# A change to a kernel

A Trainium2 kernel in Tile for eight cores. Each change is traced through the code before it is run; then its result is given, and at the end why.

## The inputs

From the reference program:

~~~python
kernel_name = 'mk_seq_preln_d2_jaxref_r8_7814f9'
~~~

The reference program's inputs, by name, type and shape, before any split over the cores:

~~~text
L0_attn_x: bfloat16 [8, 512, 128]
L0_attn_w: bfloat16 [384, 128]
L0_attn_w_out: bfloat16 [128, 128]
L0_ffn_router_w: bfloat16 [8, 128]
L0_ffn_w1: bfloat16 [8, 128, 512]
L0_ffn_b1: bfloat16 [8, 512]
L0_ffn_w2: bfloat16 [8, 512, 128]
L0_ffn_b2: bfloat16 [8, 128]
L1_attn_w_attn: bfloat16 [128, 144]
L1_attn_w_proj: bfloat16 [128, 128]
L1_ffn_w_freq_real: bfloat16 [128, 128]
L1_ffn_w_freq_imag: bfloat16 [128, 128]
L1_ffn_bias: bfloat16 [128]
~~~

## The kernel

This version passes the check below.

~~~python
import numpy as np
import ml_dtypes
import concourse.bass as bass
from concourse import mybir
F32 = mybir.dt.float32
BF = mybir.dt.bfloat16
ALU = mybir.AluOpType
ACT = mybir.ActivationFunctionType
AX = mybir.AxisListType
SCALE = float(1.0 / np.sqrt(8.0))
CAP = 129
def input_shard_spec():
    return {"L0_attn_x": (("core_a", "core_b", "hbm"), None, None)}
def _consts():
    n = 128
    i = np.arange(n)
    ident = np.eye(n)
    tri = (i[:, None] <= i[None, :]).astype(np.float64)
    ones = np.ones((n, n))
    blk = (i[:, None] // 8 == i[None, :] // 8).astype(np.float64)
    blk16 = (i[:, None] // 16 == i[None, :] // 16).astype(np.float64)
    ang = 2 * np.pi * ((i[:, None] * i[None, :]) % n) / n
    c, s = np.cos(ang), np.sin(ang)
    tri64 = np.zeros((n, n))
    tri64[:, :64] = (i[:, None] % 64 <= np.arange(64)[None, :])
    cen = np.eye(n) - 1.0 / n
    return np.concatenate([ident, tri, ones, blk, blk16, c, s, -s, tri64, cen], axis=1).astype(ml_dtypes.bfloat16)
def _fconsts():
    p = np.arange(128)
    hm = ((p[:, None] // 8) % 4 == np.arange(4)[None, :]).astype(np.float32)
    kk = ((p % 16) + 1).astype(np.float32)[:, None]
    iota9 = np.broadcast_to(np.arange(-1, 8, dtype=np.float32)[None, :], (128, 9))
    m16 = (np.arange(32)[None, :] // 16 == (p[:, None] % 32) // 16).astype(np.float32)
    selc = ((p[:, None] // 16 == np.arange(8)[None, :]) & (p[:, None] % 16 == 0)).astype(np.float32)
    mh = np.full((128, 4), -0.5, np.float32)
    return np.concatenate([hm, kk, selc, mh, np.eye(128, dtype=np.float32), np.ones((128, 128), np.float32), iota9, m16, -mh], axis=1).astype(np.float32)
def kernel(tc, ins, outs):
    nc = tc.nc
    out = outs[0]
    V, S, P, G = nc.vector, nc.scalar, nc.tensor, nc.gpsimd
    cdram = nc.inline_tensor(_consts(), name="cbf")
    fdram = nc.inline_tensor(_fconsts(), name="cf32")
    S.preload_act_table_set("natural_log_exp_and_others")
    with tc.sbuf_pool(name="c", bufs=1) as cp, tc.sbuf_pool(name="w", bufs=2) as wp, \
            tc.psum_pool(name="ps", bufs=1) as pp:
        xb = cp.tile([128, 4, 128], BF, name="xb")
        xv = ins["L0_attn_x"][:, :, :].rearrange("b (c p) d -> p (b c) d", p=128)
        nc.sync.dma_start(out=xb[:, 0:2, :], in_=xv[:, 0:2, :])
        nc.scalar.dma_start(out=xb[:, 2:4, :], in_=xv[:, 2:4, :])
        cs = cp.tile([128, 10 * 128], BF, name="cs")
        nc.sync.dma_start(out=cs[:], in_=cdram[:, :])
        w0 = cp.tile([128, 3, 128], BF, name="w0")
        nc.scalar.dma_start(out=w0[:], in_=ins["L0_attn_w"][:, :].rearrange("(k p) d -> p k d", p=128))
        cf = cp.tile([128, 318], F32, name="cf")
        nc.sync.dma_start(out=cf[:], in_=fdram[:, :])
        wout = cp.tile([128, 128], BF, name="wout")
        nc.sync.dma_start(out=wout[:], in_=ins["L0_attn_w_out"][:, :])
        rw = cp.tile([8, 128], BF, name="rw")
        nc.sync.dma_start(out=rw[:], in_=ins["L0_ffn_router_w"][:, :])
        W1r = [cp.tile([128, 4, 512], BF, name=f"w1r{g}") for g in range(2)]
        W1b = [cp.tile([128, 4, 512], BF, name=f"w1b{g}") for g in range(2)]
        W1 = [cp.tile([128, 4, 512], BF, name=f"w1_{g}") for g in range(2)]
        W2 = [cp.tile([128, 4, 4, 128], BF, name=f"w2_{g}") for g in range(2)]
        w1d = ins["L0_ffn_w1"]
        wat = cp.tile([128, 144], BF, name="wat")
        nc.sync.dma_start(out=wat[:], in_=ins["L1_attn_w_attn"][:, :])
        wpr = cp.tile([128, 128], BF, name="wpr")
        nc.sync.dma_start(out=wpr[:], in_=ins["L1_attn_w_proj"][:, :])
        wfr = cp.tile([128, 2, 128], BF, name="wfr")
        nc.sync.dma_start(out=wfr[:, 0, :], in_=ins["L1_ffn_w_freq_real"][:, :])
        nc.sync.dma_start(out=wfr[:, 1, :], in_=ins["L1_ffn_w_freq_imag"][:, :])
        fb = cp.tile([128, 128], BF, name="fb")
        nc.sync.dma_start(out=fb[:], in_=ins["L1_ffn_bias"].rearrange("(o d) -> o d", o=1).to_broadcast([128, 128]))
        for g in range(2):
            es = slice(4 * g, 4 * g + 4)
            nc.sync.dma_start(out=W1r[g][:], in_=w1d[es, :, :].rearrange("e d h -> d e h"))
            nc.sync.dma_start(out=W1b[g][:], in_=w1d[es, 127, :][None, :, :].to_broadcast([128, 4, 512]))
            nc.sync.dma_start(out=W1[g][127:128, :, :], in_=ins["L0_ffn_b1"][es, :][None, :, :])
        for g in range(2):
            es = slice(4 * g, 4 * g + 4)
            nc.sync.dma_start(out=W2[g][:], in_=ins["L0_ffn_w2"][es, :, :].rearrange("e (p k) d -> p e k d", k=4))
        b2 = cp.tile([32, 4, 128], BF, name="b2")
        G.memset(b2[:], 0.0)
        for c in range(4):
            nc.sync.dma_start(out=b2[8 * c:8 * c + 8, c, :], in_=ins["L0_ffn_b2"][:, :])
        ident, tri, ones, blk, blk16, Cc, Sc, Sn, tri64, cen = (cs[:, 128 * i:128 * i + 128] for i in range(10))
        tri64 = tri64[:, 0:64]
        hm = cf[:, 0:4]
        kk = cf[:, 4:5]
        selc = cf[:, 5:13]
        mh = cf[:, 13:17]
        idf = cf[:, 17:145]
        onesf = cf[:, 145:273]
        iota9 = cf[:, 273:282]
        m16 = cf[:, 282:314]
        ph = cf[:, 314:315]
        def mm(shape=(128, 512), dt=F32):
            return pp.tile(list(shape), dt, name="mm", tag="ch", bufs=3)
        def wt(shape=(128, 512)):
            return pp.tile(list(shape), F32, name="wt", tag="w", bufs=1)
        def unit(shape=(128, 2, 4, 128)):
            return pp.tile(list(shape), F32, name="u", tag="u", bufs=2)
        def sm(shape, dt=F32, name="t", bufs=4):
            return wp.tile(list(shape), dt, name=name, tag=name, bufs=bufs)
        xn1 = cp.tile([128, 4, 128], BF, name="xn1")
        xn2 = cp.tile([128, 4, 128], BF, name="xn2")
        G.memset(xn2[:, :, 127:128], 1.0)
        xnT = cp.tile([128, 4, 128], BF, name="xnT")
        kTx = cp.tile([128, 4, 128], BF, name="kTx")
        kTm = [cp.tile([128, 4, 128], BF, name=f"kTm{i}") for i in range(4)]
        Kt = cp.tile([128, 4, 128], BF, name="Kt")
        Vt = cp.tile([128, 4, 128], BF, name="Vt")
        qsT = cp.tile([128, 4, 128], BF, name="qsT")
        x1 = cp.tile([128, 4, 128], F32, name="x1")
        x2 = cp.tile([128, 4, 128], F32, name="x2")
        xn2T = cp.tile([128, 4, 128], BF, name="xn2T")
        sc = cp.tile([128, 4, 8], F32, name="sc")
        Va = cp.tile([128, 4, 9], BF, name="Va")
        G.memset(Va[:], 1.0)
        def stats(srcs):
            k = len(srcs)
            mv = sm([128, k, 2], name=f"mv{k}")
            for i, s in enumerate(srcs):
                st = sm([128, 6], name="st")
                V.bn_stats(out=st[:], in_=s)
                V.bn_aggr(out=mv[:, i, :], in_=st[:])
            return mv
        def ln(srcs, dsts, n=128, mv=None):
            k = len(srcs)
            mv = mv or stats(srcs)
            ve = sm([128, k], name=f"ve{k}")
            V.tensor_scalar(out=ve[:, :, None], in0=mv[:, :, 1:2], scalar1=1e-5, scalar2=None, op0=ALU.add)
            rs = sm([128, k], name=f"rs{k}")
            G.tensor_tensor(out=rs[:], in0=ve[:], in1=mh[:, 0:k], op=ALU.pow)
            for i, (s, d) in enumerate(zip(srcs, dsts or [])):
                V.tensor_scalar(out=d[:, 0:n], in0=s[:, 0:n], scalar1=mv[:, i, 0:1], scalar2=rs[:, i:i + 1], op0=ALU.subtract, op1=ALU.mult)
            return mv, ve, rs
        def transp(srcs, dst, eng):
            t = mm((128, 4, 128), BF)
            for i, s in enumerate(srcs):
                P.transpose(t[:, i, :], s, ident)
            (S.copy if eng is S else V.tensor_copy)(out=dst, in_=t[:, 0:len(srcs), :])
        wT = cp.tile([128, 3, 128], BF, name="wT")
        transp([w0[:, k, :] for k in range(3)], wT[:], S)
        rq = cp.tile([128, 4, 16], F32, name="rq")
        HF = [dict(hf=h, c2=slice(2 * h, 2 * h + 2), cc=[2 * h, 2 * h + 1]) for h in range(2)]
        def p1_ln(H):
            ln([xb[:, c, :] for c in H["cc"]], [xn1[:, c, :] for c in H["cc"]])
        def p1_proj(H):
            c2 = H["c2"]
            transp([xn1[:, c, :] for c in H["cc"]], xnT[:, c2, :], S)
            m = mm()
            P.matmul(m[:, 0:256], lhsT=wT[:, 1, :], rhs=xnT[:, c2, :].rearrange("p a b -> p (a b)"), start=True, stop=True)
            u = H["u"] = unit((128, 2, 512))
            for i, c in enumerate(H["cc"]):
                P.matmul(u[:, i, 0:384], lhsT=xnT[:, c, :], rhs=wT[:].rearrange("p a b -> p (a b)"), start=True, stop=True)
            S.activation(out=kTx[:, c2, :].rearrange("p a b -> p (a b)"), in_=m[:, 0:256], func=ACT.Exp, scale=SCALE)
        def p1_soft(H):
            c2, u = H["c2"], H["u"]
            ke = sm([128, 2, 128], BF, name="ke", bufs=2)
            S.activation(out=ke[:], in_=u[:, :, 128:256], func=ACT.Exp, scale=SCALE)
            q3 = u[:, :, 0:128].rearrange("p c (h l) -> p c h l", l=8)
            qm = sm([128, 2, 16], name="qm", bufs=2)
            V.tensor_reduce(out=qm[:], in_=q3, axis=AX.X, op=ALU.max)
            qe = H["qe"] = sm([128, 2, 16, 8], name="qe", bufs=2)
            V.tensor_tensor(out=qe[:], in0=q3, in1=qm[:, :, :, None].to_broadcast([128, 2, 16, 8]), op=ALU.subtract)
            V.tensor_scalar(out=Kt[:, c2, :], in0=ke[:], scalar1=1e-6, scalar2=None, op0=ALU.add)
            S.activation(out=qe[:], in_=qe[:], func=ACT.Exp, scale=SCALE)
            S.copy(out=Vt[:, c2, :], in_=u[:, :, 256:384])
        def p1_norm(H):
            c2, qe = H["c2"], H["qe"]
            kn = mm()
            for i, c in enumerate(H["cc"]):
                for c3 in range(c + 1):
                    P.matmul(kn[:, i * 128:(i + 1) * 128], lhsT=(tri if c3 == c else ones), rhs=Kt[:, c3, :], start=(c3 == 0), stop=(c3 == c))
            lk = H["lk"] = sm([128, 256], name="lk", bufs=2)
            S.activation(out=lk[:], in_=kn[:, 0:256], func=ACT.Ln)
            S.activation(out=lk[:], in_=lk[:], func=ACT.Exp, scale=-1.0)
            for i in range(4):
                V.tensor_scalar(out=kTm[i][:, c2, :], in0=kTx[:, c2, :], scalar1=1e-6, scalar2=hm[:, i:i + 1], op0=ALU.add, op1=ALU.mult)
            qs = sm([128, 2, 128], BF, name="qs", bufs=2)
            V.tensor_tensor(out=qs[:].rearrange("p a b -> p (a b)"), in0=qe[:].rearrange("p c h l -> p (c h l)"), in1=lk[:], op=ALU.mult)
            transp([qs[:, i, :] for i in range(2)], qsT[:, c2, :], S)
            qsum = sm([128, 2, 16], name="qsum", bufs=2)
            V.tensor_reduce(out=qsum[:], in_=qe[:], axis=AX.X, op=ALU.add)
            V.reciprocal(out=rq[:, c2, :], in_=qsum[:])
        for st in (p1_ln, p1_proj, p1_soft, p1_norm):
            for H in HF:
                st(H)
        lk = HF[1]["lk"]
        dum = cp.tile([1, 2], F32, name="dum")
        rwd = cp.tile([8, 128], F32, name="rwd")
        rwh = cp.tile([8, 2, 128], BF, name="rwh")
        rw127 = cp.tile([8, 1], F32, name="rw127")
        G.tensor_copy(out=rw127[:], in_=rw[:, 127:128])
        G.tensor_scalar(out=rwd[:], in0=rw[:], scalar1=rw127[:, 0:1], scalar2=None, op0=ALU.subtract)
        G.tensor_copy(out=rwh[:, 0, :], in_=rwd[:])
        G.tensor_tensor(out=rwh[:, 1, :], in0=rwd[:], in1=rwh[:, 0, :], op=ALU.subtract)
        t = mm((128, 4, 128), BF)
        rwT = cp.tile([128, 2, 8], BF, name="rwT")
        for i in range(2):
            P.transpose(t[:, i, 0:8], rwh[:, i, :], ident[0:8, 0:8])
        V.tensor_copy(out=rwT[:], in_=t[:, 0:2, 0:8])
        for e in range(8):
            G.tensor_tensor(out=W1[e // 4][0:127, e % 4, :], in0=W1r[e // 4][0:127, e % 4, :], in1=W1b[e // 4][0:127, e % 4, :], op=ALU.subtract)
        def l0_units(H):
            H["A"] = []
            for c in H["cc"]:
                A = wp.tile([128, 4, 4, 128], BF, name="A", tag="A", bufs=5)
                H["A"].append(A)
                for g in range(2):
                    u = unit()
                    for i in range(4):
                        for jj in range(2):
                            j = 2 * g + jj
                            P.matmul(u[:, jj, i, :], lhsT=kTm[i][32 * j:32 * j + 32, c, :], rhs=qsT[32 * j:32 * j + 32, c, :], start=True, stop=True)
                    uf = u[:].rearrange("p j i t -> p (j i) t")
                    af = A[:, 2 * g:2 * g + 2, :, :].rearrange("p j i t -> p (j i) t")
                    tm = tri[:, None, :].to_broadcast([128, 8, 128])
                    if g == 0 and c == H["cc"][0]:
                        V.tensor_tensor(out=af, in0=uf, in1=tm, op=ALU.mult)
                    else:
                        S.copy(out=af, in_=uf)
                        if H["hf"] == 0:
                            V.tensor_tensor(out=af, in0=af, in1=tm, op=ALU.mult)
                        else:
                            G.affine_select(out=af, in_=af, pattern=[[0, 8], [1, 128]], compare_op=ALU.is_ge, fill=0.0, base=0, channel_multiplier=-1)
        def l0_out(H):
            hf, c2 = H["hf"], H["c2"]
            st = wt((128, 4, 128))
            n0 = 0 if hf else 1
            for k in range(n0, 2):
                c = 2 * hf + k
                for c3 in range(c):
                    P.matmul(st[:, k, :], lhsT=Kt[:, c3, :], rhs=Vt[:, c3, :], start=(c3 == 0), stop=(c3 == c - 1))
            Sb = sm([128, 2, 128], BF, name="Sb", bufs=2)
            V.tensor_tensor(out=Sb[:, n0:, :], in0=st[:, n0:2, :], in1=blk[:, None, :].to_broadcast([128, 2 - n0, 128]), op=ALU.mult)
            y = wt((128, 2, 128))
            first = True
            for ci in range(2):
                c = 2 * hf + ci
                if ci >= n0:
                    P.matmul(y[:, ci, :], lhsT=qsT[:, c, :], rhs=Sb[:, ci, :], start=first, stop=False, skip_group_check=True)
                    first = False
                for h in range(16):
                    P.matmul(y[:, ci, 8 * h:8 * h + 8], lhsT=H["A"][ci][:, h // 4, h % 4, :], rhs=Vt[:, c, 8 * h:8 * h + 8], start=first, stop=(h == 15), skip_group_check=True)
                    first = False
            yb = sm([128, 2, 128], BF, name="yb2", bufs=2)
            V.tensor_tensor(out=yb[:].rearrange("p c (h l) -> p c h l", l=8), in0=y[:].rearrange("p c (h l) -> p c h l", l=8), in1=rq[:, c2, :, None].to_broadcast([128, 2, 16, 8]), op=ALU.mult)
            yT = sm([128, 2, 128], BF, name="yT2", bufs=2)
            transp([yb[:, 0, :], yb[:, 1, :]], yT[:], V if hf else S)
            m = mm((128, 2, 128))
            for ci in range(2):
                P.matmul(m[:, ci, :], lhsT=ident, rhs=xb[:, 2 * hf + ci, :], start=(ci == 0), stop=False, skip_group_check=True)
            for ci in range(2):
                P.matmul(m[:, ci, :], lhsT=yT[:, ci, :], rhs=wout[:], start=False, stop=True, skip_group_check=True)
            H["mv"] = stats([m[:, ci, :] for ci in range(2)])
            S.copy(out=x1[:, c2, :], in_=m[:])
        scr = cp.tile([128, 4, 8, 16], F32, name="scr")
        def router(H):
            hf, c2, cc_ = H['hf'], H['c2'], H['cc']
            ln([x1[:, c, :] for c in cc_], [xn2[:, c, :] for c in cc_], n=127, mv=H['mv'])
            transp([xn2[:, c, :] for c in cc_], xn2T[:, c2, :], V if hf else S)
        def router_b(H):
            hf, c2, cc_ = H['hf'], H['c2'], H['cc']
            m = mm()
            for i, c in enumerate(cc_):
                for k in range(2):
                    P.matmul(m[:, 8 * i:8 * i + 8], lhsT=xn2T[:, c, :], rhs=rwT[:, k, :], start=(k == 0), stop=(k == 1))
            lg = m[:, 0:16].rearrange("p (c e) -> p c e", e=8)
            rm = sm([128, 2], name="rm")
            V.tensor_reduce(out=rm[:], in_=lg, axis=AX.X, op=ALU.max)
            z = sm([128, 2, 8], name="z")
            V.tensor_tensor(out=z[:], in0=lg, in1=rm[:, :, None].to_broadcast([128, 2, 8]), op=ALU.subtract)
            S.activation(out=z[:], in_=z[:], func=ACT.Tanh, scale=0.5)
            dn = sm([128, 2, 8], name="dn")
            V.tensor_scalar(out=dn[:], in0=z[:], scalar1=-1.0, scalar2=1.0, op0=ALU.mult, op1=ALU.add)
            V.reciprocal(out=dn[:], in_=dn[:])
            V.scalar_tensor_tensor(out=z[:], in0=z[:], scalar=1.0, in1=dn[:], op0=ALU.add, op1=ALU.mult)
            V.tensor_reduce(out=rm[:], in_=z[:], axis=AX.X, op=ALU.add)
            V.reciprocal(out=rm[:], in_=rm[:])
            V.tensor_tensor(out=sc[:, c2, :], in0=z[:], in1=rm[:, :, None].to_broadcast([128, 2, 8]), op=ALU.mult)
            H['scr'] = V.tensor_copy(out=scr[:, c2, :, :], in_=sc[:, c2, :, None].to_broadcast([128, 2, 8, 16]))
        def router_c(H):
            hf, c2, cc_ = H['hf'], H['c2'], H['cc']
            for c in cc_:
                P.transpose(pT[:, c * 128:(c + 1) * 128], scr[:, c, :, :].rearrange("p e k -> p (e k)"), idf)
            with tc.issue_after(HF[1]['scr'].ins):
                V.tensor_copy(out=pr[:, hf * 256:hf * 256 + 256], in_=pT[:, hf * 256:hf * 256 + 256])
        wkr = cp.tile([128, 16, 8], BF, name="wkr")
        G.tensor_copy(out=wkr[:], in_=wat[:, None, 128:136].to_broadcast([128, 16, 8]))
        hmb = cp.tile([128, 4, 128], BF, name="hmb")
        G.tensor_copy(out=hmb[:], in_=hm[:, :, None].to_broadcast([128, 4, 128]))
        AT = cp.tile([128, 128], BF, name="AT")
        BT = cp.tile([128, 128], BF, name="BT")
        Mf = cp.tile([128, 128], BF, name="Mf")
        m = mm()
        P.matmul(m[:, 0:128], lhsT=wfr[:, 0, :], rhs=Cc, start=True, stop=False)
        P.matmul(m[:, 0:128], lhsT=wfr[:, 1, :], rhs=Sc, start=False, stop=True)
        S.mul(AT[:], m[:, 0:128], 1.0 / 128)
        m = mm()
        P.matmul(m[:, 0:128], lhsT=wfr[:, 1, :], rhs=Cc, start=True, stop=False)
        P.matmul(m[:, 0:128], lhsT=wfr[:, 0, :], rhs=Sn, start=False, stop=True)
        S.mul(BT[:], m[:, 0:128], 1.0 / 128)
        m = mm()
        P.matmul(m[:, 0:128], lhsT=AT[:], rhs=Cc, start=True, stop=False)
        P.matmul(m[:, 0:128], lhsT=BT[:], rhs=Sn, start=False, stop=True)
        S.copy(out=Mf[:], in_=m[:, 0:128])
        Mc = cp.tile([128, 128], BF, name="Mc")
        m = mm()
        P.matmul(m[:, 0:128], lhsT=cen, rhs=Mf[:], start=True, stop=True)
        S.copy(out=Mc[:], in_=m[:, 0:128])
        wpT = cp.tile([128, 1, 128], BF, name="wpT")
        transp([wpr[:]], wpT[:], S)
        WP = cp.tile([128, 2, 128], BF, name="WP")
        G.tensor_copy(out=WP[:, 0, :], in_=wpr[:])
        m = mm()
        P.matmul(m[:, 0:128], lhsT=wpT[:, 0, :], rhs=Mc[:], start=True, stop=True)
        S.copy(out=WP[:, 1, :], in_=m[:, 0:128])
        l0_units(HF[0])
        l0_out(HF[0])
        l0_units(HF[1])
        S.activation(out=dum[:, 0:1], in_=HF[1]['A'][1][0:1, 2, 0, 0:1], func=ACT.Gelu)
        l0_out(HF[1])
        pr = cp.tile([128, 512], F32, name="pr")
        pT = wt()
        hT = [[cp.tile([128, 4, 256], BF, name=f"hT{e}_{hf}") for hf in range(2)] for e in range(8)]
        def gelu(hf, pre={}, post={}):
            xr = xn2T[:, 2 * hf:2 * hf + 2, :].rearrange("p a b -> p (a b)")
            for e in range(8):
                for f in pre.get(e, []):
                    f()
                u = unit((128, 4, 256))
                w1e = W1[e // 4][:, e % 4, :].rearrange("d (p k) -> d k p", k=4)
                for k in range(4):
                    P.matmul(u[:, k, :], lhsT=w1e[:, k, :], rhs=xr, start=True, stop=True)
                S.activation(out=hT[e][hf][:], in_=u[:], func=ACT.Gelu)
                for f in post.get(e, []):
                    f()
        tk = pT
        CH = [None] * 4
        def moe_mm(c, gs=(0, 1), lazy=False):
            us = [(mm if c == 0 or (c, g) in ((1, 0), (2, 0)) else wt)((128, 4, 128))[:] if g in gs else None for g in range(2)]
            def one(g, e, k):
                P.matmul(us[g][:, e, :], lhsT=hT[4 * g + e][c // 2][:, k, (c % 2) * 128:(c % 2) * 128 + 128], rhs=W2[g][:, e, k, :], start=(k == 0), stop=(k == 3))
            todo = [(g, e, k) for g in gs for e in range(4) for k in range(4)]
            if lazy:
                return us, [lambda a=a: one(*a) for a in todo]
            for a in todo:
                one(*a)
            return us
        us0, q0 = [None, None], None
        def fill0(g):
            u_, q = moe_mm(0, (g,), lazy=True)
            us0[g] = u_[g]
            return q
        qa = [lambda a=a: P.matmul(us0[0][:, a // 4, :], lhsT=hT[a // 4][0][:, a % 4, 0:128], rhs=W2[0][:, a // 4, a % 4, :], start=(a % 4 == 0), stop=(a % 4 == 3)) for a in range(16)]
        qa.insert(0, lambda: fill0(0))
        H0, H1 = HF
        with tc.manual_schedule(engines={mybir.EngineType.PE}):
            router(H0)
            router_b(H0)
            gelu(0, {}, {1: [lambda: router(H1)], 2: [lambda: router_b(H1)], 4: [lambda: router_c(H0)],
                         5: qa[0:5], 6: qa[5:9] + [lambda: router_c(H1)], 7: qa[9:17]})
        junk = cp.tile([128, 512], F32, name="junk")
        junk2 = cp.tile([128, 512], F32, name="junk2")
        thf = cp.tile([128, 1], F32, name="thf")
        def c1(name):
            return cp.tile([128, 1], F32, name=name)
        def count(th):
            cnt = sm([128, 1], name="cnt")
            V.tensor_scalar(out=junk[:], in0=pr[:], scalar1=th[:, 0:1], scalar2=None, op0=ALU.is_ge, op1=ALU.add, accum_out=cnt[:])
            cT = sm([128, 32], name="cT")
            V.transpose(out=cT[:], in_=cnt[:, 0:1].to_broadcast([128, 32]))
            cM = sm([128, 32], name="cM")
            n = sm([128, 1], name="n")
            V.scalar_tensor_tensor(out=cM[:], in0=cT[:], scalar=CAP - 0.5, in1=m16, op0=ALU.is_ge, op1=ALU.mult, accum_out=n[:])
            return cT, n
        def axpy(out, a, x, y):
            V.scalar_tensor_tensor(out=out[:], in0=x, scalar=a, in1=y, op0=ALU.mult, op1=ALU.add)
            return out
        with tc.issue_after(HF[1]['scr'].ins):
            mvp = stats([pr[:, 0:256]])
        sg, wa, wb, lo0, th1, b2_, lo1, th2, b3_, hi = (c1(f"q{i}") for i in range(10))
        G.tensor_tensor(out=sg[:], in0=mvp[:, 0, 1:2], in1=ph, op=ALU.pow)
        V.tensor_scalar(out=wa[:], in0=sg[:], scalar1=2.0 / 17.0, scalar2=None, op0=ALU.mult)
        axpy(lo0, -0.33, sg[:], mvp[:, 0, 0:1])
        axpy(th1, wa[:, 0:1], kk, lo0[:])
        G.tensor_scalar(out=wb[:], in0=wa[:], scalar1=1.0 / 16.0, scalar2=None, op0=ALU.mult)
        axpy(b2_, wb[:, 0:1], kk, lo0[:])
        _, n1 = count(th1)
        axpy(th2, wa[:, 0:1], n1[:], b2_[:])
        axpy(lo1, wa[:, 0:1], n1[:], lo0[:])
        V.tensor_tensor(out=b3_[:], in0=lo1[:], in1=wb[:], op=ALU.add)
        cT, n2 = count(th2)
        axpy(hi, wb[:, 0:1], n2[:], b3_[:])
        jk = V.scalar_tensor_tensor(out=junk[:], in0=pr[:], scalar=hi[:, 0:1], in1=pr[:], op0=ALU.is_lt, op1=ALU.mult)
        cl = sm([128, 32], name="cl")
        G.tensor_scalar(out=cl[:], in0=cT[:], scalar1=CAP - 0.5, scalar2=None, op0=ALU.is_lt)
        G.tensor_tensor(out=cl[:], in0=cl[:], in1=m16, op=ALU.mult)
        G.tensor_tensor(out=cl[:], in0=cl[:], in1=cT[:], op=ALU.mult)
        cnh = sm([128, 8], name="cnh")
        with tc.issue_after(jk.ins):
            V.max(out=cnh[:], in_=cl[:])
        m8 = sm([128, 8], name="m8")
        V.max(out=m8[:], in_=junk[:])
        oh9 = sm([128, 9], name="oh9")
        G.tensor_scalar(out=oh9[:], in0=iota9, scalar1=cnh[:, 0:1], scalar2=CAP - 1.0, op0=ALU.add, op1=ALU.is_equal)
        oh = sm([128, 8], name="oh")
        G.tensor_tensor(out=oh[:], in0=oh9[:, 0:8], in1=oh9[:, 1:9], op=ALU.add)
        oh2 = sm([128, 8], name="oh2")
        V.scalar_tensor_tensor(out=oh2[:], in0=oh[:], scalar=0.5, in1=m8[:], op0=ALU.mult, op1=ALU.mult, accum_out=thf[:])
        thD = sm([128, 8], name="thD")
        V.tensor_scalar(out=thD[:], in0=selc, scalar1=thf[:, 0:1], scalar2=None, op0=ALU.mult)
        m = tk[:, 64:72]
        gates = cp.tile([128, 4, 8], F32, name="gates")
        gatb = cp.tile([128, 4, 8], BF, name="gatb")
        msk = cp.tile([128, 4, 8], F32, name="msk")
        gTb = cp.tile([32, 128], BF, name="gTb")
        def moe_gT(ps):
            P.transpose(ps, gatb[:].rearrange("p c e -> p (c e)"), ident)
            V.tensor_copy(out=gTb[:], in_=ps)
        TB = [None] * 4
        slow = [False]
        def moe_gate(c, us, gs=(0, 1)):
            if TB[c] is None:
                TB[c] = sm([128, 8, 128], BF, name="tb", bufs=3)
            tb = TB[c]
            for g in gs:
                if g == 0 and c == 2 and not slow[0]:
                    for e in range(4):
                        S.activation(out=tb[:, e, :], in_=us[g][:, e, :], func=ACT.Copy, scale=gates[:, c, e:e + 1])
                else:
                    V.tensor_tensor(out=tb[:, 4 * g:4 * g + 4, :], in0=us[g], in1=gates[:, c, 4 * g:4 * g + 4, None].to_broadcast([128, 4, 128]), op=ALU.mult)
        def moe_acc(c):
            ch = CH[c] = pp.tile([128, 512], F32, name="ch", tag="ch", bufs=3)
            P.matmul(ch[:, 0:128], lhsT=gTb[:], rhs=b2[:, c, :], start=True, stop=False, skip_group_check=True)
            for e in range(8):
                P.matmul(ch[:, 0:128], lhsT=ident, rhs=TB[c][:, e, :], start=False, stop=(e == 7), skip_group_check=True)
            V.tensor_tensor(out=x2[:, c, :], in0=ch[:, 0:128], in1=x1[:, c, :], op=ALU.add)
            LN3[c] = ln([x2[:, c, :]], [xn3[:, c, :]])
        LN3 = [None] * 4
        late = [None]
        xn3 = cp.tile([128, 4, 128], BF, name="xn3")
        xn3T = cp.tile([128, 4, 128], BF, name="xn3T")
        q1T = cp.tile([128, 4, 128], BF, name="q1T")
        k1m = cp.tile([128, 4, 4, 128], BF, name="k1m")
        wid = [128, 128, 128, 130]
        og = [cp.tile([128, wid[c]], BF, name=f"og{c}") for c in range(4)]
        every = [cp.tile([128, 8, wid[c]], BF, name=f"every{c}") for c in range(4)]
        G.memset(og[3][:, 128:130], 0.0)
        fs = cp.tile([128, 5], F32, name="fs")
        xM = cp.tile([128, 4, 128], F32, name="xM")
        def prep_T(c):
            xT = CH[c][:].bitcast(BF)[:, 800:928]
            P.transpose(xT, xn3[:, c, :], ident)
            V.tensor_copy(out=xn3T[:, c, :], in_=xT)
        def prep_qk(c):
            ch = CH[c]
            mv, ve, rs = LN3[c]
            P.matmul(ch[:, 0:128], lhsT=wkr[:].rearrange("p a b -> p (a b)"), rhs=xn3T[:, c, :], start=True, stop=True, skip_group_check=True)
            P.matmul(ch[:, 144:272], lhsT=wat[:, 0:128], rhs=xn3T[:, c, :], start=True, stop=True, skip_group_check=True)
            P.matmul(ch[:, 480:488], lhsT=xn3T[:, c, :], rhs=wat[:, 136:144], start=True, stop=True, skip_group_check=True)
            P.matmul(ch[:, 272:400], lhsT=xn3T[:, c, :], rhs=Mc[:], start=True, stop=True, skip_group_check=True)
            kr = sm([128, 128], BF, name="kr", bufs=2)
            V.tensor_copy(out=kr[:], in_=ch[:, 0:128])
            S.copy(out=q1T[:, c, :], in_=ch[:, 144:272])
            late[0] = V.tensor_tensor(out=k1m[:, c, :, :], in0=hmb[:], in1=kr[:, None, :].to_broadcast([128, 4, 128]), op=ALU.mult)
            V.tensor_copy(out=Va[:, c, 0:8], in_=ch[:, 480:488])
            sd = sm([128, 1], name="sd")
            G.tensor_tensor(out=sd[:], in0=ve[:], in1=rs[:], op=ALU.mult)
            S.activation(out=xM[:, c, :], in_=ch[:, 272:400], func=ACT.Copy, scale=sd[:, 0:1])
        U = [(c, sb, g) for c in range(4) for sb in [c] + list(range(c)) for g in range(2)]
        N = len(U)
        PT = [None] * N
        def score(n, shift=None):
            c, sb, g = U[n]
            u = unit()
            for i in range(4):
                for jj in range(2):
                    j = 2 * g + jj
                    P.matmul(u[:, jj, i, :], lhsT=k1m[32 * j:32 * j + 32, sb, i, :], rhs=q1T[32 * j:32 * j + 32, c, :], start=True, stop=shift is None, skip_group_check=shift is not None)
                    if shift:
                        P.matmul(u[:, jj, i, :], lhsT=shift[0][:, 4 * j + i, :], rhs=shift[1][:], start=False, stop=True, skip_group_check=True)
            Pt = PT[n] = wp.tile([128, 8, 128], BF, name="Pt", tag="Pt", bufs=8)
            S.activation(out=Pt[:], in_=u[:].rearrange("p j i t -> p (j i) t"), func=ACT.Exp, scale=SCALE)
            if sb == c:
                if g == 0 or shift:
                    G.affine_select(out=Pt[:], in_=Pt[:], pattern=[[0, 8], [1, 128]], compare_op=ALU.is_ge, fill=0.0, base=0, channel_multiplier=-1)
                else:
                    V.tensor_tensor(out=Pt[:], in0=Pt[:], in1=tri[:, None, :].to_broadcast([128, 8, 128]), op=ALU.mult)
        def av(n):
            c, sb, g = U[n]
            first = n == U.index((c, c, 0))
            last = n + 1 == N or U[n + 1][0] != c
            for k in range(8):
                h = 8 * g + k
                P.matmul(CH[c][:, 9 * h:9 * h + 9], lhsT=PT[n][:, k, :], rhs=Va[:, sb, :], start=first and k == 0, stop=last, skip_group_check=True)
            if last:
                y9 = CH[c][:, 0:144].rearrange("p (h n) -> p h n", n=9)
                rd = sm([128, 16], name="rd")
                V.reciprocal(out=rd[:, :, None], in_=y9[:, :, 8:9])
                j16 = sm([128, 16], name="j16")
                V.scalar_tensor_tensor(out=j16[:, :, None], in0=rd[:, :, None], scalar=1.0, in1=y9[:, :, 8:9], op0=ALU.mult, op1=ALU.max, accum_out=fs[:, c:c + 1])
                yb = YB[c] = sm([128, 128], BF, name="yb", bufs=2)
                V.tensor_tensor(out=yb[:].rearrange("p (h l) -> p h l", l=8), in0=y9[:, :, 0:8], in1=rd[:, :, None].to_broadcast([128, 16, 8]), op=ALU.mult)
        YB, YT = [None] * 4, [None] * 4
        def tail_T(c):
            yT = YT[c] = sm([128, 128], BF, name="yT", bufs=2)
            yTp = CH[c][:].bitcast(BF)[:, 800:928]
            P.transpose(yTp, YB[c][:], ident)
            V.tensor_copy(out=yT[:], in_=yTp)
        def tail_P(c, og=og):
            m = CH[c][:, 144:400]
            P.matmul(m, lhsT=YT[c][:], rhs=WP[:].rearrange("p a b -> p (a b)"), start=True, stop=True, skip_group_check=True)
            x3 = sm([128, 128], name="x3", bufs=2)
            V.tensor_tensor(out=x3[:], in0=m[:, 0:128], in1=x2[:, c, :], op=ALU.add)
            mv, ve, rs = ln([x3[:]], None)
            x3b = sm([128, 128], name="x3b", bufs=2)
            G.tensor_tensor(out=x3b[:], in0=x3[:], in1=fb[:], op=ALU.add)
            z = sm([128, 128], name="z4", bufs=2)
            V.tensor_tensor(out=z[:], in0=m[:, 128:256], in1=xM[:, c, :], op=ALU.add)
            V.scalar_tensor_tensor(out=og[c][:, 0:128], in0=z[:], scalar=rs[:, 0:1], in1=x3b[:], op0=ALU.mult, op1=ALU.add)
        ov = out[:, :, :].rearrange("b (c p) d -> c p b d", p=128)
        with tc.collective(replica_groups=[list(range(8))], shared_outs=[t[:] for t in every], sems=4) as cc:
            def send(c):
                cc.remote_dma_broadcast_einops(every[c][:], og[c][:], remote_sem=cc.sems[c], repeat="R p f -> S p R f")
            def recv(c):
                cc.wait_inc(cc.sems[c], 16, acquire=[every[c][:]])
                nc.sync.dma_start(out=ov[c, :, 0:4, :], in_=every[c][:, 0:4, 0:128])
                (nc.scalar if c == 3 else nc.sync).dma_start(out=ov[c, :, 4:8, :], in_=every[c][:, 4:8, 0:128])
            def run(todo):
                for f in todo:
                    f()
            def flag_topk():
                nsel = sm([128, 1], name="cnt")
                with tc.issue_after(late[0].ins):
                    V.tensor_scalar(out=junk[:], in0=pr[:], scalar1=thf[:, 0:1], scalar2=None, op0=ALU.is_ge, op1=ALU.add, accum_out=nsel[:])
                V.tensor_scalar(out=fs[:, 4:5], in0=nsel[:], scalar1=float(CAP), scalar2=1e36, op0=ALU.not_equal, op1=ALU.mult)
            def flag_out():
                with nc.allow_low_precision("a flag"):
                    V.tensor_reduce(out=og[3][:, 128:129], in_=fs[:], axis=AX.X, op=ALU.add)
            with tc.manual_schedule(engines={mybir.EngineType.PE}):
                q0 = fill0(1)
                us1, q1 = moe_mm(1, (0,), lazy=True)
                fill = q0 + q1
                def thresh():
                    P.matmul(m, lhsT=onesf, rhs=thD[:], start=True, stop=True)
                    V.tensor_tensor(out=msk[:], in0=sc[:], in1=m[:, None, :].to_broadcast([128, 4, 8]), op=ALU.is_ge)
                    V.tensor_tensor(out=gates[:], in0=sc[:], in1=msk[:], op=ALU.mult)
                    G.tensor_copy(out=gatb[:], in_=gates[:])
                def gT0():
                    moe_gT(tk[:].bitcast(BF)[0:32, 512:640])
                    moe_gate(0, us0)
                def w1b():
                    u1_, q1b = moe_mm(1, (1,), lazy=True)
                    us1[1] = u1_[1]
                    run(q1b)
                    moe_gate(1, us1)
                post = {e: fill[6 * e:6 * e + 6] for e in range(5)}
                post[5] = fill[30:]
                post[6] = [gT0]
                post[7] = [w1b, lambda: moe_acc(0)]
                gelu(1, {6: [thresh]}, post)
                S.activation(out=dum[:, 1:2], in_=hT[7][1][0:1, 0, 0:1], func=ACT.Exp)
                us2, us3 = [None, None], [None, None]
                def w23(c, us, g):
                    u_, q = moe_mm(c, (g,), lazy=True)
                    us[g] = u_[g]
                    return q
                run(w23(2, us2, 0))
                moe_gate(2, us2, (0,))
                moe_acc(1)
                q = w23(2, us2, 1)
                prep_T(0)
                run(q[:8])
                prep_qk(0)
                prep_T(1)
                run(q[8:])
                score(0)
                prep_qk(1)
                moe_gate(2, us2, (1,))
                score(1)
                def w3(g):
                    run(w23(3, us3, g))
                    moe_gate(3, us3, (g,))
                X = {0: [lambda: moe_acc(2)],
                     1: [lambda: w3(0)],
                     2: [lambda: av(0), lambda: av(1), lambda: prep_T(2)],
                     3: [lambda: prep_qk(2), lambda: w3(1)],
                     4: [lambda: tail_T(0), lambda: av(2), lambda: av(4)],
                     5: [lambda: av(3), lambda: tail_P(0), lambda: send(0), lambda: av(5)],
                     6: [lambda: moe_acc(3)],
                     7: [lambda: tail_T(1), lambda: prep_T(3)],
                     8: [lambda: av(6), lambda: av(8), lambda: tail_P(1), lambda: send(1), lambda: prep_qk(3)],
                     9: [lambda: av(7), lambda: av(9), flag_topk],
                     12: [lambda: tail_T(2)],
                     13: [lambda: tail_P(2), lambda: send(2)],
                     14: [lambda: av(12), lambda: av(14)],
                     15: [lambda: av(13), lambda: av(15)],
                     19: [lambda: av(19), lambda: tail_T(3), flag_out, lambda: tail_P(3), lambda: send(3), lambda: recv(0), lambda: recv(1), lambda: recv(2), lambda: recv(3)]}
                for n in (10, 11, 16, 17, 18):
                    X[n] = [lambda n=n: av(n)]
                for n in range(N):
                    if n + 2 < N:
                        score(n + 2)
                    run(X[n])
        m = mm((128, 8))
        P.matmul(m[0:1, :], lhsT=ones[:, 0:1], rhs=every[3][:, :, 128], start=True, stop=True)
        ok8 = cp.tile([1, 8], F32, name="ok8")
        okn = cp.tile([1, 1], F32, name="okn")
        V.tensor_scalar(out=ok8[:], in0=m[0:1, :], scalar1=1e30, scalar2=None, op0=ALU.is_lt, op1=ALU.add, accum_out=okn[:])
        safe = nc.values_load(okn[:].bitcast(mybir.dt.int32))
        def redo():
            slow[0] = True
            V.tensor_copy(out=junk[:], in_=pr[:])
            for r in range(17):
                m8 = sm([128, 8], name="m8")
                V.max(out=m8[:], in_=junk[:])
                if r == 16:
                    V.memset(m8[:, 1:8], -1.0)
                V.match_replace(out=junk[:], in_to_replace=m8[:], in_values=junk[:], imm_value=-2.0)
            V.tensor_tensor(out=junk2[:], in0=junk[:], in1=pr[:], op=ALU.not_equal)
            t = unit((128, 4, 128))
            for c in range(4):
                P.transpose(t[:, c, :], junk2[:, c * 128:(c + 1) * 128], idf)
            V.tensor_copy(out=msk[:], in_=t[:].rearrange("p c (e k) -> p c e k", k=16)[:, :, :, 0])
            V.tensor_tensor(out=gates[:], in0=sc[:], in1=msk[:], op=ALU.mult)
            G.tensor_copy(out=gatb[:], in_=gates[:])
            t = wt()
            moe_gT(t[:].bitcast(BF)[0:32, 0:128])
            neg = cp.tile([128, 128], BF, name="neg")
            G.memset(neg[:], 0.0)
            G.affine_select(out=neg[:], in_=neg[:], pattern=[[-1, 128]], compare_op=ALU.is_ge, fill=-1e30, base=0, channel_multiplier=1)
            sel = cp.tile([128, 16, 128], BF, name="sel")
            G.tensor_copy(out=sel[:], in_=ident[:, 0:16, None].to_broadcast([128, 16, 128]))
            og2 = [cp.tile([128, 128], BF, name=f"og2{c}") for c in range(4)]
            for c in range(4):
                u = unit((128, 8, 128))
                us = [u[:, 0:4, :], u[:, 4:8, :]]
                for e in range(8):
                    for k in range(4):
                        P.matmul(u[:, e, :], lhsT=hT[e][c // 2][:, k, (c % 2) * 128:(c % 2) * 128 + 128], rhs=W2[e // 4][:, e % 4, k, :], start=(k == 0), stop=(k == 3))
                TB[c] = None
                moe_gate(c, us)
                moe_acc(c)
                prep_T(c)
                prep_qk(c)
                mx = sm([128, 16], name="mx")
                nk = (c + 1) * 128
                for h in range(0, 16, 2):
                    j = h // 4
                    u = unit((128, 2, 512))
                    for s in range(2):
                        P.matmul(u[:, s, 0:nk].rearrange("p (a b) -> p a b", b=128), lhsT=q1T[32 * j:32 * j + 32, c, :], rhs=k1m[32 * j:32 * j + 32, 0:c + 1, h % 4 + s, :], start=True, stop=False, skip_group_check=True)
                        P.matmul(u[:, s, nk - 128:nk], lhsT=ident, rhs=neg[:], start=False, stop=True, skip_group_check=True)
                    V.tensor_reduce(out=mx[:, h:h + 2], in_=u[:, :, 0:nk], axis=AX.X, op=ALU.max)
                nm = sm([128, 128], BF, name="nm", bufs=2)
                V.memset(nm[:, 16:128], 0.0)
                V.tensor_scalar(out=nm[:, 0:16], in0=mx[:], scalar1=-1.0, scalar2=None, op0=ALU.mult)
                t = wt((128, 128))
                nt = t[:].bitcast(BF)[:, 0:128]
                P.transpose(nt, nm[:], ident)
                nmT = sm([128, 128], BF, name="nmT", bufs=2)
                V.tensor_copy(out=nmT[:], in_=nt)
                for n in range(N):
                    if U[n][0] == c:
                        score(n, (sel, nmT))
                        av(n)
                tail_T(c)
                tail_P(c, og2)
            with tc.collective(replica_groups=[list(range(8))], shared_outs=[t[:, :, 0:128] for t in every], sems=1) as cc:
                for c in range(4):
                    cc.remote_dma_broadcast_einops(every[c][:, :, 0:128], og2[c][:], remote_sem=cc.sems[0], repeat="R p f -> S p R f")
                cc.wait_inc(cc.sems[0], 64, acquire=[t[:, :, 0:128] for t in every])
            for c in range(4):
                nc.sync.dma_start(out=ov[c, :, :, :], in_=every[c][:, :, 0:128])
        with tc.If(safe != 0x41000000, preferred_fallthrough_block=False):
            redo()
~~~

## The check

Each version is built for the chip and then run in the instruction-level simulator with its race detector on. The run must end, and the outputs must be finite and agree with the reference within bounds. A version can fail by a data race, a semaphore race, a deadlock, NaN or inf, wrong values, a read of memory that it has not written, or a refusal by the build. The simulator fills memory that was never written with NaN and refuses most reads of bytes that still belong to an earlier tile. Tile gives a tile its slot at its first write; tiles of one tag take their slots in the order in which the code first writes them, while other ready work may be reordered; a deadlock over slots is found when the kernel is built. The race detector takes semaphore waits and drains, with what follows from them, as order. Queue order serves between TensorE's matmuls and transposes, except in the row-tile case below; on another engine it does not order a compute instruction's write after an earlier compute instruction's read, whatever the distance. It also counts as data races, when nothing orders them, two engines on one PSUM bank and 32-partition quadrant, reads included; two matmuls from different row tiles of one tiling mode into one bank and quadrant; and two Pool instructions in which different Q7 cores both read or both write the same 16 partitions, the cores being counted from each operand's start partition. A wait on an engine's compute instruction covers its earlier compute instructions. Most reads of SBUF or PSUM bytes last written under another tensor's name are refused, padding included.

## Change 1, to the kernel above

~~~diff
--- before.py
+++ after.py
@@ -286,7 +286,7 @@
             for c in cc_:
                 P.transpose(pT[:, c * 128:(c + 1) * 128], scr[:, c, :, :].rearrange("p e k -> p (e k)"), idf)
             with tc.issue_after(HF[1]['scr'].ins):
-                V.tensor_copy(out=pr[:, hf * 256:hf * 256 + 256], in_=pT[:, hf * 256:hf * 256 + 256])
+                H['pr'] = V.tensor_copy(out=pr[:, hf * 256:hf * 256 + 256], in_=pT[:, hf * 256:hf * 256 + 256])
         wkr = cp.tile([128, 16, 8], BF, name="wkr")
         G.tensor_copy(out=wkr[:], in_=wat[:, None, 128:136].to_broadcast([128, 16, 8]))
         hmb = cp.tile([128, 4, 128], BF, name="hmb")
@@ -385,7 +385,8 @@
         G.tensor_tensor(out=sg[:], in0=mvp[:, 0, 1:2], in1=ph, op=ALU.pow)
         V.tensor_scalar(out=wa[:], in0=sg[:], scalar1=2.0 / 17.0, scalar2=None, op0=ALU.mult)
         axpy(lo0, -0.33, sg[:], mvp[:, 0, 0:1])
-        axpy(th1, wa[:, 0:1], kk, lo0[:])
+        with tc.issue_after(HF[1]['pr'].ins):
+            axpy(th1, wa[:, 0:1], kk, lo0[:])
         G.tensor_scalar(out=wb[:], in0=wa[:], scalar1=1.0 / 16.0, scalar2=None, op0=ALU.mult)
         axpy(b2_, wb[:, 0:1], kk, lo0[:])
         _, n1 = count(th1)
@@ -433,7 +434,7 @@
                 else:
                     V.tensor_tensor(out=tb[:, 4 * g:4 * g + 4, :], in0=us[g], in1=gates[:, c, 4 * g:4 * g + 4, None].to_broadcast([128, 4, 128]), op=ALU.mult)
         def moe_acc(c):
-            ch = CH[c] = pp.tile([128, 512], F32, name="ch", tag="ch", bufs=3)
+            ch = CH[c] = wt() if c == 3 else pp.tile([128, 512], F32, name="ch", tag="ch", bufs=3)
             P.matmul(ch[:, 0:128], lhsT=gTb[:], rhs=b2[:, c, :], start=True, stop=False, skip_group_check=True)
             for e in range(8):
                 P.matmul(ch[:, 0:128], lhsT=ident, rhs=TB[c][:, e, :], start=False, stop=(e == 7), skip_group_check=True)
@@ -525,7 +526,6 @@
         with tc.collective(replica_groups=[list(range(8))], shared_outs=[t[:] for t in every], sems=4) as cc:
             def send(c):
                 cc.remote_dma_broadcast_einops(every[c][:], og[c][:], remote_sem=cc.sems[c], repeat="R p f -> S p R f")
-            def recv(c):
                 cc.wait_inc(cc.sems[c], 16, acquire=[every[c][:]])
                 nc.sync.dma_start(out=ov[c, :, 0:4, :], in_=every[c][:, 0:4, 0:128])
                 (nc.scalar if c == 3 else nc.sync).dma_start(out=ov[c, :, 4:8, :], in_=every[c][:, 4:8, 0:128])
@@ -555,12 +555,14 @@
                 def w1b():
                     u1_, q1b = moe_mm(1, (1,), lazy=True)
                     us1[1] = u1_[1]
-                    run(q1b)
+                    run(q1b[:6])
+                    moe_acc(0)
+                    run(q1b[6:])
                     moe_gate(1, us1)
                 post = {e: fill[6 * e:6 * e + 6] for e in range(5)}
                 post[5] = fill[30:]
                 post[6] = [gT0]
-                post[7] = [w1b, lambda: moe_acc(0)]
+                post[7] = [w1b]
                 gelu(1, {6: [thresh]}, post)
                 S.activation(out=dum[:, 1:2], in_=hT[7][1][0:1, 0, 0:1], func=ACT.Exp)
                 us2, us3 = [None, None], [None, None]
@@ -568,16 +570,19 @@
                     u_, q = moe_mm(c, (g,), lazy=True)
                     us[g] = u_[g]
                     return q
-                run(w23(2, us2, 0))
+                q = w23(2, us2, 0)
+                run(q[:4])
+                moe_acc(1)
+                run(q[4:])
                 moe_gate(2, us2, (0,))
-                moe_acc(1)
                 q = w23(2, us2, 1)
                 prep_T(0)
-                run(q[:8])
+                run(q[:5])
                 prep_qk(0)
+                run(q[5:12])
+                score(0)
                 prep_T(1)
-                run(q[8:])
-                score(0)
+                run(q[12:])
                 prep_qk(1)
                 moe_gate(2, us2, (1,))
                 score(1)
@@ -589,8 +594,8 @@
                      2: [lambda: av(0), lambda: av(1), lambda: prep_T(2)],
                      3: [lambda: prep_qk(2), lambda: w3(1)],
                      4: [lambda: tail_T(0), lambda: av(2), lambda: av(4)],
-                     5: [lambda: av(3), lambda: tail_P(0), lambda: send(0), lambda: av(5)],
-                     6: [lambda: moe_acc(3)],
+                     5: [lambda: moe_acc(3), lambda: av(3), lambda: tail_P(0), lambda: send(0), lambda: av(5)],
+                     6: [],
                      7: [lambda: tail_T(1), lambda: prep_T(3)],
                      8: [lambda: av(6), lambda: av(8), lambda: tail_P(1), lambda: send(1), lambda: prep_qk(3)],
                      9: [lambda: av(7), lambda: av(9), flag_topk],
@@ -598,7 +603,7 @@
                      13: [lambda: tail_P(2), lambda: send(2)],
                      14: [lambda: av(12), lambda: av(14)],
                      15: [lambda: av(13), lambda: av(15)],
-                     19: [lambda: av(19), lambda: tail_T(3), flag_out, lambda: tail_P(3), lambda: send(3), lambda: recv(0), lambda: recv(1), lambda: recv(2), lambda: recv(3)]}
+                     19: [lambda: av(19), lambda: tail_T(3), flag_out, lambda: tail_P(3), lambda: send(3)]}
                 for n in (10, 11, 16, 17, 18):
                     X[n] = [lambda n=n: av(n)]
                 for n in range(N):
~~~

### Trace

1. The hunks, in the diff's order.
 - `router_c`: keeps the handle of the `pr` copy as `H['pr']`.
 - `th1`: its `axpy` goes inside `tc.issue_after(HF[1]['pr'].ins)`.
 - `moe_acc`: for `c == 3` the accumulator comes from `wt()` (tag `w`, `bufs=1`), otherwise from tag `ch` (`bufs=3`).
 - `send`/`recv`: merged, so each send is followed by its `wait_inc` and the two output DMAs.
 - `w1b`: `moe_acc(0)` runs after 6 of 16 matmuls of `q1b`; it leaves `post[7]`.
 - Prologue of the attention: `moe_acc(1)` after 4 matmuls of `us2[0]`; the splits of `q` become 5, 7 and 4; `score(0)` precedes `prep_T(1)`.
 - `X`: `moe_acc(3)` moves from 6 to the front of 5; the four `recv` leave 19.

2. PSUM budget. `ch` has 3 tiles of one bank, `w` one bank, `u` two tiles of `2*4*128*4 = 4096` bytes, so two banks each. The sum is 3 + 1 + 4 = 8 banks, unchanged. A `wt()` tile has shape [128, 512] F32, 2048 bytes, so the offsets that `prep_qk` uses (up to 488) and the bitcast columns 800:928 of 1024 fit.

3. Is the `issue_after` edge legal and acyclic? `H['pr']` is set for both halves, since `router_c(H1)` runs in `gelu(0)` at e = 6, before `th1` is written. Copy and `axpy` are both on Vector, and the copy depends on `pT`, not on `th1`. `count(th1)` reads all of `pr` anyway. The edge points backwards in the code, and nothing that the copy waits for depends on `th1`, so no cycle.

4. Slots of `ch` around the moved `moe_acc(0)` and `moe_acc(1)`. First writes in order: `us0[0]`, `us0[1]`, `us1[0]`, CH[0], `us2[0]`, CH[1], CH[2]. CH[0] needs `us0[0]` released: `gT0` in `post[6]` gates both halves of chunk 0 before `post[7]`. `us2[0]` takes the place of `us0[1]`, also gated there. CH[1] needs `us1[0]`, whose last reader is `moe_gate(1, us1)` at the end of `w1b`, ahead of CH[1] in the code. CH[2] needs `us2[0]`, read by `moe_gate(2, us2, (0,))` in the prologue. None of those readers depends on a later PE instruction, so the manual PE order is satisfiable.

5. Does `moe_acc(0)` inside `q1b` disturb the open groups of `us1[1]`? That tile is a `wt()` tile in another bank from CH[0]. Group starts clear `has_written` bits only in their own bank, as the Trainium skill's PSUM page states for the zero region. Six matmuls leave expert 1 half done (k = 0, 1 of 4), in its own bank, so the partial sum survives. Likewise `us2[0]` split after 4 against CH[1]: different banks.

6. Operands of the early `score(0)`. It reads `k1m[:, 0]` and `q1T[:, 0]`, both written by `prep_qk(0)` just before. `U[0] = (0, 0, 0)`. `us2[1]` sits in `w`, with matmuls split 5 + 7 + 4 = 16, complete before `moe_gate(2, us2, (1,))`.

7. The main path of CH[3] in `w`. From `pT` on, the `w` tiles run: `pT`, `us1[1]`, `us2[1]`, `us3[0]` (X[1]), `us3[1]` (X[3]), CH[3] (X[5]). `w3(1)` ends with `moe_gate(3, us3, (1,))`, the last reader of `us3[1]`, before X[5]. `TB[3]` is complete there. CH[3] then lives until `tail_P(3)` in X[19]. Between X[5] and X[19] nothing calls `wt()`: `score` takes `u`, the others use `CH`. So the main pass has no conflict on `w`.

8. The early waits. Every core issues `send(c)` ahead of its own `wait_inc(cc.sems[c], 16, ...)`, and each chunk has its own semaphore. The send of chunk 0 needs no other core's send of that chunk, so the cores' waits for the same chunk close no cycle. Which engine carries the wait is not in the printed lines; all cores run one program, so the order is symmetric. The output DMAs still follow the wait on `every[c]`.

9. `moe_acc` has another caller: `redo()`, traced at build because it sits under `tc.If`. It calls `wt()` once for `moe_gT`, then in each trip `t = wt((128, 128))` for the transposed `nm`. Trip c = 0: CH[0] in `ch`, then `t` in `w`, read by `V.tensor_copy(out=nmT[:], in_=nt)`, released. Trips 1 and 2 are alike.

10. Trip c = 3: can `t` get the single slot of `w`? `moe_acc(3)` now makes CH[3] a `wt()` tile, first written by `P.matmul(ch[:, 0:128], ...)`; the slot is free then, since trip 2's `t` is done. `prep_T(3)` and `prep_qk(3)` use it. Then `P.transpose(nt, nm[:], ident)` is the first write of a new `w` tile, and must wait for the release of CH[3].

11. The release of CH[3] needs all its accessors, and later lines still use it: `av(n)` with `P.matmul(CH[c][:, 9 * h:9 * h + 9], ...)`, then `tail_T(3)` and `tail_P(3)`. `av(n)` needs `PT[n]`, from the Exp of `score(n, (sel, nmT))`, whose matmuls read `rhs=shift[1][:]`, that is `nmT`. `nmT` is the copy of `nt`. So the chain is: transpose into `nt` waits for CH[3]'s release, which waits for `av`, which waits for `score`, `nmT` and the transpose. The cycle holds in any reordering, as every link is data or the only slot. Before the change, CH[3] was in `ch`, and `t` alone held `w`.

12. Does it matter that the branch is not taken at run time? Instructions in an `If` are scheduled and given slots at build like the rest, and a slot deadlock is found there. The main path shows no fault, so nothing precedes it. The forecast is that the build finds the slot cycle of tag `w` in the `c = 3` trip of `redo()`, a deadlock that is certain on every schedule.

Verdict before the run: it deadlocks (chance of passing: 3 in 100).

### Result

The version deadlocked.

~~~text
concourse.bass_interp.DeadlockException: Deadlock detected!
Tile u_2665 (needed by I-2666, InstMatmult from kernel.py::483) is waiting for a slot of tag 'u' (without tag= or offset=, a tile's tag is its name) of pool 'ps' (bufs=2); all of that tag's slots are held by u_2609, u_2637.
Tile wt_2605 (needed by I-2606, InstMatmult from kernel.py::668) is waiting for a slot of tag 'w' of pool 'ps' (bufs=1); all of that tag's slots are held by wt_2519.
If the tiles on a line above must be live at the same time, raise bufs= for their tag or give some of them another tag.
Core 0, ins I-2608, InstTensorCopy from kernel.py::670 deadlocked waiting for instruction I-2606, InstMatmult from kernel.py::668 to complete in instruction I-2608
Core 0, ins I-2611, InstMatmult from kernel.py::485 deadlocked waiting for instruction I-2608, InstTensorCopy from kernel.py::670 to complete in instruction I-2611
Core 0, ins I-2612, InstMatmult from kernel.py::483 deadlocked waiting for instruction I-2611, InstMatmult from kernel.py::485 to start in instruction I-2612
Core 0, ins I-2613, InstMatmult from kernel.py::485 deadlocked waiting for instruction I-2608, InstTensorCopy from kernel.py::670 to complete in instruction I-2613
Core 0, ins I-2613, InstMatmult from kernel.py::485 deadlocked waiting for instruction I-2611, InstMatmult from kernel.py::485 to start in instruction I-2613
Core 0, ins I-2613, InstMatmult from kernel.py::485 deadlocked waiting for instruction I-2612, InstMatmult from kernel.py::483 to start in instruction I-2613
Core 0, ins I-2614, InstMatmult from kernel.py::483 deadlocked waiting for instruction I-2611, InstMatmult from kernel.py::485 to start in instruction I-2614
Core 0, ins I-2615, InstMatmult from kernel.py::485 deadlocked waiting for instruction I-2611, InstMatmu
~~~

## Trying a fix

Steps 10 and 11 found it: `wt_2605` is `t`, `wt_2519` is `CH[3]`; copy I-2608 waits for transpose I-2606, and shift matmul I-2611 for I-2608. The tag `u` line follows from this. The message is cut. Repair: keep `redo()`'s `CH[3]` out of `w`; `slow[0]` marks that pass.

~~~diff
--- before.py
+++ after.py
@@ -435,5 +435,5 @@
                     V.tensor_tensor(out=tb[:, 4 * g:4 * g + 4, :], in0=us[g], in1=gates[:, c, 4 * g:4 * g + 4, None].to_broadcast([128, 4, 128]), op=ALU.mult)
         def moe_acc(c):
-            ch = CH[c] = wt() if c == 3 else pp.tile([128, 512], F32, name="ch", tag="ch", bufs=3)
+            ch = CH[c] = wt() if c == 3 and not slow[0] else pp.tile([128, 512], F32, name="ch", tag="ch", bufs=3)
             P.matmul(ch[:, 0:128], lhsT=gTb[:], rhs=b2[:, c, :], start=True, stop=False, skip_group_check=True)
             for e in range(8):
~~~

`redo()` sets `slow[0]` before it calls `moe_acc`, so its third-chunk `CH[3]` takes a `ch` slot, free once `CH[0]` has been used up, and `t` has `w` alone. PSUM stays at 8 banks. The main pass keeps `CH[3]` in `w`, where no `wt()` follows until `redo()`. The remaining risk is a race or ordering fault, hidden so far, in the early waits and output DMAs or in the moved matmuls; the recount found none. Chance of passing: 88 in 100.

The patched version passed the check.

The run confirms that the slot cycle is gone and no further fault shows; the patched version was not run on a chip. The patch cures the fault for the check and gives up nothing in the main pass: only the `CH[3]` of `redo()` returns to `ch`, as before the change. The forecast's "third-chunk `CH[3]`" is wrong: counted from c = 0, it is the fourth chunk. The moved matmuls and early waits passed together, so none is proven alone.

## Why change 1 failed

The deciding rule stands in the check text and the message: a tile gets its slot at its first write, and waits while every slot of its tag is held. Tag `w` has one. Before the change every `CH[c]` sat in `ch`, which has three slots, so `t = wt((128, 128))` in `redo()` met no live `w` tile.

On a chip. The build stops while the instructions are being ordered, so no program exists and nothing reaches a chip.

The trace in hindsight. The forecast was right. Steps 9 to 11 decided it, and the message confirms step 12 that the `If` arm is given slots.

Step 5 has a slip, "leave expert 1 half done": in `us1[1]` g is 1, so `hT[4 * g + e]` is expert 5. The bank argument is unaffected.

Step 8 left open which engine carries the wait. By default `cc.wait_inc` executes nothing and holds no engine; later accesses of `every[c]` wait. The patched version keeps that merge, the earlier `moe_acc(0)` and `moe_acc(1)`, and the main-pass `CH[3]` in `w`, so the check accepts them together.

To carry over. When a shared helper's tile moves to another tag, trace each caller, including one inside a branch that is not taken, and ask whether a later tile of that tag must be written while every slot is held, before any of the held tiles has had its last use.
